# A change to a kernel

A Trainium2 kernel in raw Bass. Each change is traced through the code before it is run; then its result is given, and at the end why.

## The inputs

From the reference program:

~~~python
kernel_name = 'mk_vit_tower_cls_d1_tok_img768_r4_fd944c'
~~~

The reference program's inputs, by name, type and shape:

~~~text
x: float32 [16, 3, 96, 96]
cls_tok: float32 [1, 1, 192]
L0_tok_W: float32 [192, 3, 16, 16]
L0_tok_b: float32 [192]
L0_attn_W_q: float32 [192, 192]
L0_attn_W_k: float32 [192, 192]
L0_attn_W_v: float32 [192, 192]
L0_attn_W_o: float32 [192, 192]
L0_ffn_Wg: float32 [192, 8]
L0_ffn_bg: float32 [8]
L0_ffn_W1: float32 [8, 192, 768]
L0_ffn_b1: float32 [8, 768]
L0_ffn_W2: float32 [8, 768, 192]
L0_ffn_b2: float32 [8, 192]
~~~

## The kernel

This version passes the check below. Parts that the changes do not touch are left out, as marked.

~~~python
import concourse.bass as bass
from concourse import mybir
from contextlib import ExitStack, nullcontext
F32 = mybir.dt.float32
BF16 = mybir.dt.bfloat16
FP16 = mybir.dt.float16
F32R = mybir.dt.float32r
I32 = mybir.dt.int32
U32 = mybir.dt.uint32
ALU = mybir.AluOpType
ACT = mybir.ActivationFunctionType
AX = mybir.AxisListType
IMAGES = 16
SEQ = 37
GROUP = 3
TOK = GROUP * SEQ
N = IMAGES * SEQ
TILES = -(-N // TOK)
ROWS = [min(TOK, N - t * TOK) for t in range(TILES)]
D = 192
DA, DB = 128, D - 128
HEADS, HD = 12, 16
LH = 3
LD = LH * HD
HALF = 2 * LD
# ... lines 26 to 28 left out
E = 8
F = 768
FC = F // 128
EPS = 1e-5
BLK = 128
CAP = -(-N // BLK) * BLK
MAXB = CAP // BLK
SPARE = E * CAP
NB = (2 * N - E) // BLK + E
MINB = -(-2 * N // BLK)
C_TOK, C_GATE, C_IDX, C_X = 0, 1, 3, 3 + E
PAY = C_X + D
XIN = PAY + DB
# ... lines 42 to 61 stand in the diff
    n = mybir.dt.size(dt)
# ... lines 63 to 69 left out
        self.nc, self.at, self.end = nc, at, end
# ... lines 71 to 78 left out
def vit_block(nc, patches, w_tok, tok_rows, w_qkv, rope, packed_first, packed_rest, w1_a, w1_bb, w1_b, b1, w2,
              pad_rows, out):
    xs = nc.dram_tensor("dispatched", (SPARE + BLK, PAY), F32, kind="Internal").ap()
    ctx = ExitStack()
    with ctx:
        def sem(name):
            return ctx.enter_context(nc.semaphore(name))
        bank = [ctx.enter_context(nc.psum_tensor(f"bank{i}", [128, 512], F32)) for i in range(8)]
        slab = ctx.enter_context(nc.sbuf_tensor("slab", [128, (nc.sbuf_bytes_remaining - 64) // 4], F32))
        start = -(-(nc.sbuf_base - slab.shape[1] * 4) // 32) * 32
        top = nc.sbuf_base
        keep = Region(nc, start, top)
        first_pack = keep("first_pack", [128, words(FIRST_PARTS)])
        rest_pack = keep("rest_pack", [128, words(REST_PARTS)])
        def part(pack, parts, name):
            at = 0
            for other, (shape, dt) in parts.items():
                w = part_words(shape, dt)
                if other == name:
# ... lines 98 to 100 left out
                    flat = pack[0:shape[0], at:at + n * mybir.dt.size(dt) // 4]
                    return flat if dt == F32 else flat.bitcast(dt)
# ... lines 103 to 112 stand in the diff
        stats = keep("stats", [TOK, TILES, 6])
        mv = keep("mv", [TOK, TILES, 2])
# ... lines 115 to 120 stand in the diff
        hn2t = keep("hn2t", [HALF + 1, 2, 2, TOK])
        after_spent = keep.at
# ... lines 123 to 125 left out
        pay = keep("pay", [TOK, TILES, PAY])
# ... lines 127 to 129 left out
        gexp = keep("gexp", [TOK, TILES, 8])
        gsum = keep("gsum", [TOK, TILES])
        grec = keep("grec", [TOK, TILES])
# ... lines 133 to 140 stand in the diff
        table = keep("table", [128, NB])
        tablei = keep("tablei", [128, T_COLS], I32)
        spent = Region(nc, spent_at, after_spent)
        taken = spent("taken", [128, 3, BLK], F32R)
        y = spent("y", [BLK, 2, D])
        b1hi_sb = Region(nc, spent_at, after_spent)("b1hi_sb", [E, F], F32R)
        w_at = keep.at
# ... lines 148 to 167 stand in the diff
        y1 = moe("y1", [BLK, D])
# ... lines 169 to 174 stand in the diff
        qk = early("qk", [TOK, TILES, 2 * D])
        vp = early("vp", [TOK, TILES, QUADS, GROUP, PC])
        first = Region(nc, early.at, top)
# ... lines 178 to 182 left out
        second = Region(nc, early.at, first.at)
# ... lines 184 to 186 left out
        qs = second("qs", [HALF, 2, GROUP, LH, SEQ])
        ks = second("ks", [HALF, 2, 2, TOK])
# ... lines 189 to 194 stand in the diff
        ld_attn = sem("ld_attn")
# ... lines 196 to 202 left out
        hn_ready = sem("hn_ready")
# ... lines 204 to 213 left out
        qs_ready = sem("qs_ready")
        s_done = sem("s_done")
        less_ready = sem("less_ready")
# ... lines 217 to 227 left out
        gexp_ready = sem("gexp_ready")
        b2_split = sem("b2_split")
        chosen_ready = sem("chosen_ready")
        rank_done = sem("rank_done")
        row_ready = sem("row_ready")
        scattered = sem("scattered")
        out_first = sem("out_first")
        count_done = sem("count_done")
        table_ready = sem("table_ready")
# ... lines 237 to 245 left out
        b1_rows = sem("b1_rows")
        lo_dve = sem("lo_dve")
        lo_pool = sem("lo_pool")
        early_free = sem("early_free")
        xin_ld = [sem(f"xin_ld{b}") for b in range(2)]
        xt_done = sem("xt_done")
        xhi_ready = sem("xhi_ready")
        xlo_ready = sem("xlo_ready")
        gate_ready = sem("gate_ready")
# ... lines 255 to 261 left out
        y_ready = sem("y_ready")
# ... lines 263 to 269 stand in the diff
            return lambda b: engine.If(live > b) if b >= MINB else nullcontext()
        block = ctx.enter_context(nc.Block())
        @block.sync
        def _(sp):
# ... lines 274 to 303 left out
            sp.wait_ge(early_free, 1)
            for e in range(EARLY, E):
                load_raw(e)
# ... lines 307 to 324 stand in the diff
        def _(pool):
# ... lines 326 to 330 left out
            def split_w2(e):
                pool.wait_ge(w2_hi, e + 1)
                hl = we[:, e, W2_HL:WCOLS].rearrange("p (f c) -> p f c", c=2 * D)
                whole = raw[e][:, W2_HL:WCOLS].rearrange("p (f c) -> p f c", c=2 * D)
                nc.gpsimd.tensor_tensor(hl[:, :, D:2 * D], whole[:, :, D:2 * D], hl[:, :, 0:D], ALU.subtract)\
                    .then_inc(lo_pool, 1)
            def split_w1(e):
                pool.wait_ge(w1_hi, e + 1)
                nc.gpsimd.tensor_tensor(we[:, e, A_LO:A_LO + F], raw[e][:, A_LO:A_LO + F], we[:, e, A_HI:A_HI + F],
# ... lines 340 to 352 stand in the diff
                for j in range(2):
                    pool.indirect_dma_start(xs, bass.IndirectOffsetOnAxis(ap=rowu[0:n, t, j:j + 1], axis=0),
                                            pay[0:n, t, :], None).then_inc(scattered, 16)
            for s in range(2):
                pool.dma_start(out[N + s * BLK:N + s * BLK + BLK, :], pad_rows[:, s, C_X:PAY]).then_inc(added[s], 16)
# ... lines 358 to 364 left out
            for t in range(TILES):
                n = ROWS[t]
                pool.wait_ge(rope_ready, t + 1)
                nc.gpsimd.tensor_tensor(qk[0:n, t, :], ropec[0:n, t % 2, :], ropes[0:n, t % 2, :], ALU.add)\
                    .then_inc(qk_ready, 1)
# ... lines 370 to 376 stand in the diff
                    root(t, 1)
                    split_w2(t + 1)
# ... lines 379 to 382 left out
                if t == 5:
                    split_w1(5)
# ... lines 385 to 393 stand in the diff
            ends_at = [pool.value_load(tablei[0:1, T_END + s:T_END + s + 1], min_val=16 * (MINB // 2),
                                       max_val=8 * NB2 + 16) for s in range(2)]
# ... lines 396 to 408 left out
        def _(pe):
# ... lines 410 to 445 left out
            def fill(bk, times):
                for _ in range(times):
                    mm(bank[bk][:, 0:4 * 128], identh_sb[0:TOK, :],
                       onesh_sb[:, :].unsqueeze(1).to_broadcast([TOK, 4, 128]), start=True, stop=True)
# ... lines 450 to 470 left out
            def scores(t):
# ... lines 472 to 487 left out
                last.then_inc(s_done, 1)
            def probs_t(t):
                n = ROWS[t]
                if t >= 1:
# ... lines 492 to 497 stand in the diff
                last.then_inc(pt_done, 1)
            def values(t):
                n = ROWS[t]
                ni = n // SEQ
                if t == 0:
                    pe.wait_ge(ones_ready, 1)
                    pe.wait_ge(v_ready, TILES)
# ... lines 505 to 510 stand in the diff
                    last = mm(o[:, 0:ni, q % 2, :], pt[0:n, q, :], vp[0:n, t, q, 0:ni, :], start=True, stop=True)
                    if q % 2 == 1:
                        last.then_inc(pv_done, 1)
            def attended_t(t):
                ni = ROWS[t] // SEQ
                if t >= 1:
# ... lines 517 to 522 stand in the diff
                        c = f * TOK + SEQ * i
                        last = mm(bank[7][0:HALF, c:c + SEQ], am[:, f, i, :, :].rearrange("p g d -> p (g d)"), pick_sb[:, :],
                                  start=True, stop=True)
                last.then_inc(aot_done, 1)
            def out_project(t):
                n, b = ROWS[t], t % 2
                o = bank[7][0:n, 2 * TOK:2 * TOK + D]
                pe.wait_ge(aot_copied, t + 1)
                mm(o, ident_sb[0:n, 0:n], h[0:n, t, :], start=True, stop=False)
                for f in range(2):
                    last = mm(o, aot[:, b, f, 0:n], wo_sb[:, f, :], start=False, stop=(f == 1))
                last.then_inc(wo_done, 1)
            def gates_t(t):
                n = ROWS[t]
                pe.wait_ge(hn_ready, TILES + t + 1)
                if t >= 1:
                    pe.wait_ge(chosen_ready, t)
                tr(bank[5][0:HALF, 0:n], pay[0:n, t, C_X:C_X + HALF], ident_sb[0:n, 0:n])
                tr(bank[5][0:HALF, TOK:TOK + n], pay[0:n, t, C_X + HALF:PAY], ident_sb[0:n, 0:n])\
                    .then_inc(hnt_done, 1)
            def logits(t):
                n, b = ROWS[t], t % 2
                pe.wait_ge(hnt_copied, TILES + t + 1)
                if t == 0:
                    pe.wait_ge(ones_row, 1)
                    mm(bank[5][0:TOK, IO:IO + E], onesh_sb[0:1, 0:TOK], iota_sb, start=True, stop=True)
                o = bank[5][0:n, LG:LG + E]
                mm(o, hn2t[0:HALF, b, 0, 0:n], wg_sb[0:HALF, 0, :], start=True, stop=False)
                mm(o, hn2t[:, b, 1, 0:n], wg_sb[:, 1, :], start=False, stop=True).then_inc(lg_done, 1)
            def ranks(t):
# ... lines 553 to 572 stand in the diff
                    gates_t(i - 2)
                if i + 1 < TILES:
                    qk_t(i + 1)
                if i >= 1:
# ... lines 577 to 604 stand in the diff
                    if b >= 1:
                        pe.wait_ge(gelu_done, 2 * b - 1 + hf)
                    parts = ((xahi, A_HI), (xalo, A_HI), (xahi, A_LO), (xb1, B_HI), (xb2, B_LO))
                    for i, (x, c) in enumerate(parts):
                        rows = x.shape[0]
# ... lines 610 to 612 left out
            def hidden_t(b):
                for q, (f0, f1) in enumerate(((0, 4), (4, FC))):
                    pe.wait_ge(gelu_done, 2 * b + 2)
                    if b >= 1:
                        pe.wait_ge(htlo_ready, 2 * b - 1 + q)
                    for f in range(f0, f1):
                        last = tr(bank[3 + q][:, (f - f0) * 128:(f - f0) * 128 + 128], hid[:, f * 128:f * 128 + 128],
                                  ident_sb[:, :])
                    last.then_inc(ht_done, 1)
            def layer2(b, expert):
# ... lines 623 to 625 left out
                for f in range(FC):
# ... lines 627 to 629 left out
                    w = we[:, bass.ds(expert, 1), c:c + 2 * D].rearrange("p e c -> p (e c)")
# ... lines 631 to 653 stand in the diff
                    if b + 1 < NB:
# ... lines 655 to 662 left out
        def _(act):
# ... lines 664 to 679 left out
            def round_w1(e):
                act.wait_ge(w_raw[e], 64)
                fn(we[:, e, A_HI:A_HI + F], raw[e][:, A_LO:A_LO + F], ACT.Copy)
                fn(we[:, e, B_HI:B_HI + F], raw[e][:, B_HI:B_HI + F], ACT.Copy).then_inc(w1_hi, 1)
            def round_w2(e):
                act.wait_ge(w_raw[e], 64)
                hl = we[:, e, W2_HL:WCOLS].rearrange("p (f c) -> p f c", c=2 * D)
                whole = raw[e][:, W2_HL:WCOLS].rearrange("p (f c) -> p f c", c=2 * D)
                fn(hl[:, :, 0:D], whole[:, :, D:2 * D], ACT.Copy).then_inc(w2_hi, 1)
# ... lines 689 to 738 left out
            def copy_second(t):
# ... lines 740 to 742 left out
                    act.wait_ge(lg_done, t - 1)
# ... lines 744 to 749 stand in the diff
                fn(gexp[0:n, t, :], gmax[0:n, t, :], ACT.Exp, bias=gneg[0:n, t:t + 1],
                   accum_out=gsum[0:n, t:t + 1]).then_inc(gexp_ready, 1)
            copy_k(0)
            v_parts(TILES - 1)
            for i in range(TILES + 2):
# ... lines 755 to 764 left out
                if i < TILES:
# ... lines 766 to 791 stand in the diff
                    act.wait_ge(ht_done, 2 * b + q + 1)
                    if b >= 1:
                        act.wait_ge(l2_done, b)
                    fn(hthi[:, f0:f1, :], bank[3 + q][:, 0:(f1 - f0) * 128].rearrange("p (f s) -> p f s", s=128),
                       ACT.Copy).then_inc(hthi_ready, 1)
            def output_cross(b):
                act.wait_ge(l2_done, b + 1)
                act.wait_ge(gate_ready, b + 1)
                if b >= 1:
                    act.wait_ge(y_ready, b)
# ... lines 802 to 812 stand in the diff
                        with used(b + 1):
# ... lines 814 to 819 left out
        def _(dve):
            v = nc.vector
            steps = [0]
            def step(ins):
                steps[0] += 1
                ins.then_inc(dve_step, 1)
                dve.wait_ge(dve_step, steps[0])
# ... lines 827 to 831 left out
            def norm_apply(t, rnd):
# ... lines 833 to 835 left out
                if rnd == 0:
                    v.tensor_scalar(hn[0:n, t, :], h[0:n, t, :], mv[0:n, t, 0:1], rstd[0:n, c], ALU.subtract,
                                    ALU.mult).then_inc(hn_ready, 1)
# ... lines 839 to 844 stand in the diff
                v.tensor_tensor(we[:, e, A_LO:A_LO + F], raw[e][:, A_LO:A_LO + F], we[:, e, A_HI:A_HI + F],
                                ALU.subtract)
            def split_w1b(e):
                v.tensor_tensor(we[0:DB, e, B_LO:B_LO + F], raw[e][0:DB, B_LO:B_LO + F],
                                we[0:DB, e, B_HI:B_HI + F], ALU.subtract).then_inc(lo_dve, 1)
            def split_w1(e):
                split_w1a(e)
                split_w1b(e)
            for t in range(TILES + 1):
                if t < TILES:
# ... lines 855 to 858 left out
                    v.tensor_tensor(h[0:n, t, :], bank[t][0:n, 0:D], tokrows_sb[0:n, :], ALU.add).then_inc(h_copied, 1)
                    dve.wait_ge(h_copied, t + 1)
# ... lines 861 to 872 stand in the diff
                                       in1=b2_sb[:, :], op0=ALU.mult, op1=ALU.add).then_inc(b2_split, 1)
# ... lines 874 to 943 left out
            def choose(t):
# ... lines 945 to 949 left out
                v.tensor_reduce(gneg[0:n, t:t + 1], lg, AX.X, ALU.max, negate=True).then_inc(gneg_ready, 1)
                dve.wait_ge(gneg_ready, t + 1)
                step(v.max_index(idx, gmax[0:n, t, :], lg))
                v.tensor_tensor(chosen[0:n, t, :, :], bank[5][0:n, IO:IO + E].unsqueeze(1).to_broadcast([n, 2, E]),
# ... lines 954 to 968 stand in the diff
# ... lines 969 to 974 left out
            for i in range(TILES + 1):
# ... lines 976 to 981 left out
                if i == 0:
                    split_w1b(0)
# ... lines 984 to 1027 stand in the diff
            step(v.tensor_tensor(same[:, 1:NB], same[:, 1:NB], blockids_sb[:, NB2 + NB + 1:NB2 + 2 * NB], ALU.mult))
            v.tensor_tensor(tablei[:, T_TURN + 1:T_TURN + NB], blockids_sb[:, NB2 + 1:NB2 + NB], same[:, 1:NB],
# ... lines 1030 to 1047 stand in the diff
                                            op0=ALU.is_equal, op1=ALU.mult))
                v.tensor_tensor(gblk[:, b:b + 1], gsel[:, b % 2, 0:1], gsel[:, b % 2, 1:2], ALU.add)\
                    .then_inc(gate_ready, 1)
            def hidden_low(b):
                for q, (f0, f1) in enumerate(((0, 4), (4, FC))):
                    dve.wait_ge(hthi_ready, 2 * b + q + 1)
                    v.tensor_tensor(htlo[:, f0:f1, :],
                                    bank[3 + q][:, 0:(f1 - f0) * 128].rearrange("p (f s) -> p f s", s=128),
                                    hthi[:, f0:f1, :], ALU.subtract).then_inc(htlo_ready, 1)
            def output(b):
                dve.wait_ge(y1_ready, b + 1)
                if b >= 2:
# ... lines 1060 to 1071 stand in the diff
                        with used(b + 2):
# ... lines 1073 to 1078 left out
    rows = []
# ... lines 1080 to 1085 left out
    return np.ascontiguousarray(np.concatenate(rows, axis=1)).view(np.float32)
def constants(w_o, w_g, b_g, b2):
# ... lines 1088 to 1104 left out
    first = {"ident": np.eye(128), "image": img[:, None] == np.arange(GROUP)[None, :]}
    rest = {
# ... lines 1107 to 1110 left out
        "pick": key[None, :] == pos[:, None],
# ... lines 1112 to 1122 stand in the diff
        "expert_ids": np.concatenate([np.repeat([0.0, -1.0, 0.0], [E, E, 128 - 2 * E])[:, None], np.zeros((128, 1)),
# ... lines 1124 to 1138 left out
    x, cls_tok, wt, bt, wq, wk, wv, wo, wg, bg, w1, b1, w2, b2 = a
# ... lines 1140 to 1173 left out
~~~

## The check

Each version is built for the chip and then run in the instruction-level simulator with its race detector on. The run must end, and the outputs must be finite and agree with the reference within bounds. A version can fail by a data race, a semaphore race, a deadlock, NaN or inf, wrong values, a read of memory that it has not written, or a refusal by the build. The simulator fills memory that was never written with NaN and refuses most reads of bytes that still belong to an earlier tile. The race detector takes semaphore waits and drains, with what follows from them, as order. Queue order serves between TensorE's matmuls and transposes, except in the row-tile case below; on another engine it does not order a compute instruction's write after an earlier compute instruction's read, whatever the distance. It also counts as data races, when nothing orders them, two engines on one PSUM bank and 32-partition quadrant, reads included; two matmuls from different row tiles of one tiling mode into one bank and quadrant; and two Pool instructions in which different Q7 cores both read or both write the same 16 partitions, the cores being counted from each operand's start partition. A wait on an engine's compute instruction covers its earlier compute instructions. Most reads of SBUF or PSUM bytes last written under another tensor's name are refused, padding included.

## Change 1, to the kernel above

~~~diff
--- before.py
+++ after.py
@@ -42,20 +42,22 @@
 A_HI, A_LO, B_HI, B_LO, W2_HL = 0, F, 2 * F, 3 * F, 4 * F
 WCOLS = 4 * F + FC * 2 * D
 EARLY = 6
+GB = 2
 LG, IO, RK = 2 * TOK, 2 * TOK + E, 2 * TOK
 PC = LD + 1
-FILL_TABLE = 20
+FILL_PROBS, FILL_VALUES, FILL_ATTENDED, FILL_FIRST = 1, 1, 2, 6
 WPARTS = 3
 FH = F // 2
 NB2 = NB + NB % 2
-T_EXP, T_ROW, T_TURN, T_LIVE, T_END, T_COLS = 0, NB, 2 * NB, 3 * NB, 3 * NB + 1, 3 * NB + 3
+T_EXP, T_ROW, T_TURN, T_LIVE, T_END, T_NEED, T_COLS = 0, NB, 2 * NB, 3 * NB, 3 * NB + 1, 3 * NB + 3, 3 * NB + 4
 FIRST_PARTS = {"ident": ((128, 128), F32), "image": ((TOK, GROUP), F32)}
 REST_PARTS = {
     "ident_half": ((128, 128), BF16), "mask": ((TOK, SEQ + 1), BF16), "head_mask": ((HALF, LH), F32),
     "quad_mask": ((HALF, 2), F32), "pick": ((TOK, SEQ), F32), "w_o": ((HALF, 2, D), F32),
     "w_g": ((HALF + 1, 2, E), F32), "iota": ((1, E), BF16), "before": ((TOK, TOK + 1), BF16),
     "ones_half": ((TOK, 128), BF16), "tok_ids": ((TOK, TILES), U32), "row_base": ((1, E), BF16),
-    "steps": ((128, MAXB), F32), "lower8": ((128, E, E), F32), "block_ids": ((128, NB2 + 2 * NB), F32),
+    "steps": ((128, E, MAXB + GB), F32), "slots": ((TOK, GB, BLK), FP16), "rest_base": ((128, E), F32),
+    "row_ids": ((128, NB - GB), F32), "lower8": ((128, E, E), F32), "block_ids": ((128, NB2 + 2 * NB), F32),
     "b2": ((128, D), F32), "expert_ids": ((128, 2 + BLK), F32),
 }
 def part_words(shape, dt):
@@ -103,10 +105,12 @@
                 at += w
         ident_sb, image_sb = (part(first_pack, FIRST_PARTS, k) for k in FIRST_PARTS)
         (identh_sb, mask_sb, headmask_sb, quadmask_sb, pick_sb, wo_sb, wg_sb, iota_sb, before_sb, onesh_sb, tokids_sb,
-         rowbase_sb, steps_sb, lower8_sb, blockids_sb, b2_sb, expertids_sb) = \
+         rowbase_sb, steps_sb, slots_sb, restbase_sb, rowids_sb, lower8_sb, blockids_sb, b2_sb, expertids_sb) = \
             (part(rest_pack, REST_PARTS, k) for k in REST_PARTS)
         wo_sb = wo_sb.rearrange("p (f c) -> p f c", f=2)
         wg_sb = wg_sb.rearrange("p (f c) -> p f c", f=2)
+        steps_sb = steps_sb.rearrange("p (a b) -> p a b", a=E)
+        slots_sb = slots_sb.rearrange("p (a b) -> p a b", a=GB)
         lower8_sb = lower8_sb.rearrange("p (a b) -> p a b", a=E)
         b1lo_sb = keep("b1lo_sb", [E, F], F32R)
         h = keep("h", [TOK, TILES, D])
@@ -115,6 +119,7 @@
         veps = keep("veps", [TOK, TILES])
         rstd = keep("rstd", [TOK, TILES])
         nhalf = keep("nhalf", [128, 1])
+        minus = keep("minus", [128, 1])
         preload = keep("preload", [128, 1])
         spent_at = keep.at
         aot = keep("aot", [HALF, 2, 2, TOK])
@@ -133,8 +138,7 @@
         chosen = keep("chosen", [TOK, TILES, 2, E], BF16)
         b2hi_sb = keep("b2hi_sb", [128, D], F32R)
         b2hl_sb = keep("b2hl_sb", [128, D], F32R)
-        rowsel = keep("rowsel", [TOK, 2, 2, E])
-        rowf = keep("rowf", [TOK, TILES, 2])
+        rowsum = keep("rowsum", [TOK, TILES, GB])
         rowu = keep("rowu", [TOK, TILES, 2], U32)
         blocks = keep("blocks", [128, E])
         ends = keep("ends", [128, E])
@@ -148,20 +152,18 @@
         we = Region(nc, w_at, top)("we", [128, E, WCOLS], F32R)
         raw = [Region(nc, w_at + e * WCOLS * 4, top)(f"raw{e}", [128, WCOLS], F32) for e in range(E)]
         moe = Region(nc, w_at + E * WCOLS * 4, top)
+        scratch = Region(nc, moe.at, top)
         xin = moe("xin", [BLK, 2, XIN])
+        over = scratch("over", [128, E, MAXB + GB])
+        blocks8 = scratch("blocks8", [128, E, E])
+        passed = scratch("passed", [128, 2, NB - GB, E])
+        rest = scratch("rest", [128, E])
+        tmp_nb = scratch("tmp_nb", [128, 2, NB - GB])
+        assert scratch.at <= moe.at
         xahi = moe("xahi", [DA, BLK], F32R)
         xalo = moe("xalo", [DA, BLK], F32R)
         xb1 = moe("xb1", [128, BLK], F32R)
         xb2 = moe("xb2", [DB + 2, BLK], F32R)
-        scratch = Region(nc, moe.at, top)
-        over = scratch("over", [128, E, MAXB])
-        blocks8 = scratch("blocks8", [128, E, E])
-        passed = scratch("passed", [128, 2, NB, E])
-        rest = scratch("rest", [128, E])
-        same = scratch("same", [128, NB])
-        inuse = scratch("inuse", [128, NB2])
-        finals = scratch("finals", [128, 2])
-        tmp_nb = scratch("tmp_nb", [128, 2, NB])
         hid = moe("hid", [BLK, F])
         hthi = moe("hthi", [128, FC, BLK], F32R)
         htlo = moe("htlo", [128, FC, BLK], F32R)
@@ -169,6 +171,10 @@
         gsel = moe("gsel", [BLK, 2, 2])
         gblk = moe("gblk", [BLK, NB])
         tokblk = moe("tokblk", [BLK, NB], U32)
+        xgate = moe("xgate", [BLK, GB, C_IDX + 2])
+        same = moe("same", [128, NB])
+        inuse = moe("inuse", [128, NB2])
+        finals = moe("finals", [128, 2])
         early = Region(nc, w_at + EARLY * WCOLS * 4, top)
         wqkv_sb = early("wqkv_sb", [HALF, 2, 3 * D])
         rope_sb = early("rope_sb", [TOK, 2, D])
@@ -189,6 +195,11 @@
         probs = second("probs", [TOK, QUADS, TOK])
         pt = second("pt", [TOK, QUADS, TOK])
         am = second("am", [TOK, 2, GROUP, 2, LD])
+        xdup = second("xdup", [TOK, TILES, 2 * DB])
+        place = Region(nc, max(second.at, first.at), top)
+        place.at = second.at
+        place_oneh = place("oneh", [TOK, TILES, GB * BLK])
+        oneh = place_oneh
         ld_x = [sem(f"ld_x{t}") for t in range(TILES)]
         ld_w = [sem(f"ld_w{c}") for c in range(WPARTS)]
         ld_embed = sem("ld_embed")
@@ -263,7 +274,19 @@
         added = [sem(f"added{b}") for b in range(2)]
         turns_ready = sem("turns_ready")
         fixed = sem("fixed")
+        b1_rest = sem("b1_rest")
+        xg_ld = sem("xg_ld")
+        late_low = sem("late_low")
+        taken_first = sem("taken_first")
+        gathered = sem("gathered")
+        oneh_ready = sem("oneh_ready")
+        xdup_ready = sem("xdup_ready")
+        pool_step = sem("pool_step")
+        gated = sem("gated")
         dve_step = sem("dve_step")
+        def columns_of(b):
+            at, m = (b * BLK, GB * BLK) if b < GB else (0, BLK)
+            return slice(at, at + BLK), slice(m + at, m + at + BLK)
         def blocks_in_use(engine):
             engine.wait_ge(table_ready, 1)
             live = engine.value_load(tablei[0:1, T_LIVE:T_LIVE + 1], min_val=MINB, max_val=NB)
@@ -307,18 +330,22 @@
             for t in range(TILES - 2, TILES):
                 store_h(t)
             def load_block(b):
+                u = b - GB
                 row = sp.value_load(tablei[0:1, T_ROW + b:T_ROW + b + 1], min_val=0, max_val=SPARE)
-                if b >= 2:
-                    sp.wait_ge(xt_done, b - 1)
+                if u >= 2:
+                    sp.wait_ge(xt_done, u - 1)
                     sp.wait_ge(gate_ready, b - 1)
-                sp.dma_start(xin[:, b % 2, 0:PAY], xs[bass.ds(row, BLK), :]).then_inc(xin_ld[b % 2], 16)
-                sp.dma_start(xin[:, b % 2, PAY:XIN], xs[bass.ds(row, BLK), C_X + DA:PAY]).then_inc(xin_ld[b % 2], 16)
+                sp.dma_start(xin[:, u % 2, 0:PAY], xs[bass.ds(row, BLK), :]).then_inc(xin_ld[u % 2], 16)
+                sp.dma_start(xin[:, u % 2, PAY:XIN], xs[bass.ds(row, BLK), C_X + DA:PAY]).then_inc(xin_ld[u % 2], 16)
+            sp.wait_ge(table_ready, 1)
             sp.wait_ge(scattered, 32 * TILES)
-            sp.wait_ge(table_ready, 1)
-            load_block(0)
-            load_block(1)
+            load_block(GB)
+            for g in range(GB):
+                at = 1 + g * CAP
+                sp.dma_start(xgate[:, g, :], xs[at:at + BLK, 0:C_IDX + 2]).then_inc(xg_ld, 16)
+            load_block(GB + 1)
             used = blocks_in_use(sp)
-            for b in range(2, NB):
+            for b in range(GB + 2, NB):
                 with used(b):
                     load_block(b)
         @block.gpsimd
@@ -340,13 +367,23 @@
                                         ALU.subtract)
                 nc.gpsimd.tensor_tensor(we[0:DB, e, B_LO:B_LO + F], raw[e][0:DB, B_LO:B_LO + F],
                                         we[0:DB, e, B_HI:B_HI + F], ALU.subtract).then_inc(lo_pool, 1)
-            def bias_rows(e0, e1):
+            def bias_rows(e0, e1, signals):
                 if e1 > EARLY:
                     pool.wait_ge(early_free, 1)
-                pool.dma_start(we[DB:DB + 1, e0:e1, B_LO:B_LO + F], b1[e0:e1, :]).then_inc(b1_rows, 16)
-                pool.dma_start(we[DB + 1:DB + 2, e0:e1, B_LO:B_LO + F], b1lo_sb[e0:e1, :]).then_inc(b1_rows, 16)
+                pool.dma_start(we[DB:DB + 1, e0:e1, B_LO:B_LO + F], b1[e0:e1, :]).then_inc(signals, 16)
+                pool.dma_start(we[DB + 1:DB + 2, e0:e1, B_LO:B_LO + F], b1lo_sb[e0:e1, :]).then_inc(signals, 16)
+            def gates(t):
+                n = ROWS[t]
+                pool.wait_ge(gexp_ready, t + 1)
+                nc.gpsimd.tensor_tensor(grec[0:n, t:t + 1], gsum[0:n, t:t + 1], minus[0:n, :], ALU.pow)\
+                    .then_inc(pool_step, 1)
+                pool.wait_ge(pool_step, t + 1)
+                nc.gpsimd.tensor_tensor(pay[0:n, t, C_GATE:C_GATE + 2], gexp[0:n, t, 0:2],
+                                        grec[0:n, t:t + 1].to_broadcast([n, 2]), ALU.mult).then_inc(gated, 1)
             def dispatch(t):
                 n = ROWS[t]
+                gates(t)
+                pool.wait_ge(gated, t + 1)
                 pool.wait_ge(row_ready, t + 1)
                 if t == 0:
                     pool.wait_ge(padded, 32)
@@ -370,7 +407,7 @@
             pool.wait_ge(b1_hi, 1)
             nc.gpsimd.tensor_tensor(b1lo_sb[:, :], b1raw_sb[:, :], b1hi_sb[:, :], ALU.subtract).then_inc(b1_lo, 1)
             pool.wait_ge(b1_lo, 1)
-            bias_rows(0, EARLY)
+            bias_rows(0, EARLY, b1_rows)
             for t in range(TILES):
                 if t < 3:
                     split_w1(t + 1)
@@ -385,9 +422,10 @@
                 if t >= 3:
                     root(t, 1)
                     dispatch(t - 3)
-            bias_rows(EARLY, E)
+            bias_rows(EARLY, E, b1_rest)
             for t in range(TILES - 3, TILES):
                 dispatch(t)
+            split_w2(EARLY - 1)
             pool.wait_ge(out_first, 16 * TILES)
             used = blocks_in_use(pool)
             pool.wait_ge(turns_ready, 1)
@@ -492,6 +530,7 @@
                     pe.wait_ge(pt_copied, t)
                 else:
                     pe.wait_ge(v_ready, TILES - 1)
+                fill(2, 4 if t == 0 else FILL_PROBS)
                 pe.wait_ge(p_ready, t + 1)
                 for q in range(QUADS):
                     last = tr(bank[2][0:n, TOK * q:TOK * q + TOK], probs[:, q, 0:n], ident_sb[0:TOK, 0:TOK])
@@ -505,6 +544,7 @@
                     pe.wait_ge(hnt_copied, TILES)
                 else:
                     pe.wait_ge(am_ready, 2 * t)
+                fill(3, FILL_VALUES)
                 pe.wait_ge(pt_copied, t + 1)
                 for q in range(QUADS):
                     o = bank[3 + q // 2][0:TOK, 0:2 * GROUP * PC].rearrange("p (i g c) -> p i g c", g=2, c=PC)
@@ -517,6 +557,7 @@
                     pe.wait_ge(h2_ready, t)
                 else:
                     pe.wait_ge(rope_ready, TILES)
+                fill(7, FILL_ATTENDED)
                 for f in range(2):
                     pe.wait_ge(am_ready, 2 * t + f + 1)
                     for i in range(ni):
@@ -553,20 +594,35 @@
                 n = ROWS[t]
                 pe.wait_ge(chosen_ready, t + 1)
                 pe.wait_ge(ks_ready, min(TILES, t + 5))
-                if t >= 1:
+                if 1 <= t < TILES - 1:
                     pe.wait_ge(row_ready, t)
-                o = bank[1][0:n, RK:RK + E]
+                if t == TILES - 1:
+                    pe.wait_ge(qs_ready, TILES)
+                o = bank[1 if t < TILES - 1 else 6][0:n, RK:RK + E]
                 for j in range(2):
                     mm(o, before_sb[0:n, 0:n], chosen[0:n, t, j, :], start=(j == 0), stop=False)
                     for u in range(t):
                         mm(o, onesh_sb[0:ROWS[u], 0:n], chosen[0:ROWS[u], u, j, :], start=False, stop=False)
                 mm(o, onesh_sb[0:1, 0:n], rowbase_sb, start=False, stop=True).then_inc(rank_done, 1)
+            def gather(t):
+                n = ROWS[t]
+                m = GB * BLK
+                if t == 0:
+                    pe.wait_ge(less_ready, TILES)
+                    mm(bank[0][:, 0:2 * m], onesh_sb[:, :], before_sb[:, TOK:TOK + 1].to_broadcast([TOK, 2 * m]),
+                       start=True, stop=False)
+                pe.wait_ge(oneh_ready, t + 1)
+                pe.wait_ge(xdup_ready, t + 1)
+                mm(bank[0][:, 0:m], pay[0:n, t, C_X:C_X + DA], oneh[0:n, t, :], start=False, stop=False)
+                last = mm(bank[0][:, m:2 * m], xdup[0:n, t, :], oneh[0:n, t, :], start=False, stop=(t == TILES - 1))
+                if t == TILES - 1:
+                    last.then_inc(gathered, 1)
             pe.wait_ge(ld_rest, 16)
+            fill(0, 3)
             qk_t(0)
             project(TILES - 1)
-            for i in range(TILES + 1):
-                if i < TILES:
-                    scores(i)
+            for i in range(TILES):
+                scores(i)
                 if i >= 1:
                     attended_t(i - 1)
                 if i >= 2:
@@ -577,28 +633,37 @@
                     out_project(i - 1)
                 if i >= 2:
                     logits(i - 2)
-                if i < TILES:
-                    probs_t(i)
+                probs_t(i)
                 if i >= 3:
                     ranks(i - 3)
-                if i < TILES:
-                    values(i)
+                values(i)
+            attended_t(TILES - 1)
+            gates_t(TILES - 2)
+            ranks(TILES - 3)
+            gather(0)
+            out_project(TILES - 1)
+            logits(TILES - 2)
+            gather(1)
+            gather(2)
+            gates_t(TILES - 1)
             ranks(TILES - 2)
-            gates_t(TILES - 1)
+            gather(3)
             logits(TILES - 1)
             ranks(TILES - 1)
+            gather(4)
+            gather(5)
             for t in range(TILES):
                 for j in range(2):
-                    last = mm(bank[0][:, 0:E], onesh_sb[0:ROWS[t], :], chosen[0:ROWS[t], t, j, :],
+                    last = mm(bank[5][:, 0:E], onesh_sb[0:ROWS[t], :], chosen[0:ROWS[t], t, j, :],
                               start=(t == 0 and j == 0), stop=(t == TILES - 1 and j == 1))
             last.then_inc(count_done, 1)
-            pe.wait_ge(table_ready, 1)
+            fill(3, FILL_FIRST)
             def block_t(b):
-                pe.wait_ge(xin_ld[b % 2], 32 * (b // 2 + 1))
-                if b >= 1:
-                    pe.wait_ge(xlo_ready, b)
-                tr(bank[0][:, 0:BLK], xin[:, b % 2, C_X:C_X + DA], ident_sb[:, :])
-                tr(bank[0][:, BLK:2 * BLK], xin[:, b % 2, C_X + DA:XIN], ident_sb[:, :]).then_inc(xt_done, 1)
+                u = b - GB
+                pe.wait_ge(xin_ld[u % 2], 32 * (u // 2 + 1))
+                pe.wait_ge(xlo_ready, b)
+                tr(bank[0][:, 0:BLK], xin[:, u % 2, C_X:C_X + DA], ident_sb[:, :])
+                tr(bank[0][:, BLK:2 * BLK], xin[:, u % 2, C_X + DA:XIN], ident_sb[:, :]).then_inc(xt_done, 1)
             def layer1(b, expert):
                 pe.wait_ge(xlo_ready, b + 1)
                 for hf in range(2):
@@ -631,23 +696,38 @@
                     mm(o[:, 0:2 * D], hthi[:, f, :], w, start=(f == 0), stop=False)
                     w = we[:, bass.ds(expert, 1), c:c + D].rearrange("p e c -> p (e c)")
                     mm(o[:, 0:D], htlo[:, f, :], w, start=False, stop=False)
-                pe.wait_ge(gate_ready, b + 1)
+                if b < GB:
+                    pe.wait_ge(taken_first, b + 1)
+                else:
+                    pe.wait_ge(gate_ready, b + 1)
                 mm(o[:, 0:D], taken[:, b % 3, :], b2hl_sb[:, :], start=False, stop=True).then_inc(l2_done, 1)
             def expert_of(b):
                 return pe.value_load(tablei[0:1, T_EXP + b:T_EXP + b + 1], min_val=0, max_val=E - 1)
-            fill(3, FILL_TABLE)
-            pe.wait_ge(scattered, 32 * TILES)
             pe.wait_ge(early_free, 1)
-            block_t(0)
-            pe.wait_ge(lo_dve, 7)
-            pe.wait_ge(lo_pool, 9)
-            pe.wait_ge(b1_rows, 64)
+            pe.wait_ge(lo_dve, 2)
+            pe.wait_ge(lo_pool, 2)
+            pe.wait_ge(b1_rows, 32)
             pe.wait_ge(b2_split, 1)
-            expert = expert_of(0)
-            layer1(0, expert)
-            block_t(1)
+            layer1(0, 0)
+            for b in range(GB):
+                hidden_t(b)
+                if b + 1 < GB:
+                    layer1(b + 1, b + 1)
+                else:
+                    block_t(GB)
+                layer2(b, b)
+            pe.wait_ge(table_ready, 1)
+            pe.wait_ge(lo_dve, 4)
+            pe.wait_ge(lo_pool, 10)
+            pe.wait_ge(b1_rest, 32)
+            expert = expert_of(GB)
+            need = pe.value_load(tablei[0:1, T_NEED:T_NEED + 1], min_val=1, max_val=2)
+            pe.wait_ge(late_low, need)
+            layer1(GB, expert)
+            block_t(GB + 1)
+            pe.wait_ge(late_low, 2)
             used = blocks_in_use(pe)
-            for b in range(NB):
+            for b in range(GB, NB):
                 following = expert_of(b + 1) if b + 1 < NB else None
                 with used(b):
                     hidden_t(b)
@@ -744,6 +824,11 @@
                 fn(hn2t[0:HALF, b, :, 0:n],
                    bank[5][0:HALF, 0:2 * TOK].rearrange("p (f s) -> p f s", s=TOK)[:, :, 0:n], ACT.Copy)\
                     .then_inc(hnt_copied, 1)
+            def duplicate(t):
+                n = ROWS[t]
+                act.wait_ge(hn_ready, TILES + t + 1)
+                fn(xdup[0:n, t, :].rearrange("p (a c) -> p a c", a=2),
+                   pay[0:n, t, C_X + DA:PAY].unsqueeze(1).to_broadcast([n, 2, DB]), ACT.Copy).then_inc(xdup_ready, 1)
             def gate_exp(t):
                 n = ROWS[t]
                 act.wait_ge(gneg_ready, t + 1)
@@ -766,26 +851,26 @@
                     turned(i)
                 if i >= 2:
                     gate_exp(i - 2)
+                    duplicate(i - 2)
                 if i + 1 < EARLY:
                     round_w1(i + 1)
                     round_w2(i + 1)
-            for e in range(EARLY, E):
-                round_w2(e)
-                round_w1(e)
             def tokens_high(b):
-                act.wait_ge(xt_done, b + 1)
+                if b < GB:
+                    act.wait_ge(gathered, 1)
+                else:
+                    act.wait_ge(xt_done, b - GB + 1)
                 if b >= 1:
                     act.wait_ge(l1_done, 2 * b)
-                fn(xahi[:, :], bank[0][:, 0:BLK], ACT.Copy)
-                fn(xb1[:, :], bank[0][:, BLK:2 * BLK], ACT.Copy)
-                fn(xb2[0:DB, :], bank[0][0:DB, BLK:2 * BLK], ACT.Copy).then_inc(xhi_ready, 1)
+                xa, xb = columns_of(b)
+                fn(xahi[:, :], bank[0][:, xa], ACT.Copy)
+                fn(xb1[:, :], bank[0][:, xb], ACT.Copy)
+                fn(xb2[0:DB, :], bank[0][0:DB, xb], ACT.Copy).then_inc(xhi_ready, 1)
             def gelu(b, halves=(0, 1)):
                 for hf in halves:
                     act.wait_ge(l1_done, 2 * b + hf + 1)
                     if b >= 1:
                         act.wait_ge(ht_done, 2 * b)
-                    else:
-                        act.wait_ge(table_ready, 1)
                     fn(hid[:, hf * FH:hf * FH + FH], bank[1 + hf][:, 0:FH], ACT.Gelu).then_inc(gelu_done, 1)
             def hidden_high(b):
                 for q, (f0, f1) in enumerate(((0, 4), (4, FC))):
@@ -802,11 +887,24 @@
                 fn(y1[:, :], bank[6 + b % 2][:, D:2 * D], ACT.Copy, scale=gblk[:, b:b + 1]).then_inc(y1_ready, 1)
             fn(preload[:, :], nhalf[:, :], ACT.Gelu)
             tokens_high(0)
+            round_w2(EARLY)
             gelu(0, (0,))
             tokens_high(1)
             gelu(0, (1,))
+            hidden_high(0)
+            round_w1(EARLY)
+            gelu(1)
+            hidden_high(1)
+            tokens_high(2)
+            for e in range(EARLY + 1, E):
+                round_w1(e)
+                round_w2(e)
+            for b in range(GB):
+                output_cross(b)
+            gelu(GB)
+            tokens_high(GB + 1)
             used = blocks_in_use(act)
-            for b in range(NB):
+            for b in range(GB, NB):
                 with used(b):
                     hidden_high(b)
                     if b + 1 < NB:
@@ -839,6 +937,7 @@
                     return
                 v.tensor_scalar(pay[0:n, t, C_X:PAY], bank[7][0:n, 2 * TOK:2 * TOK + D], mv[0:n, t, 0:1], rstd[0:n, c], ALU.subtract,
                                 ALU.mult).then_inc(hn_ready, 1)
+            v.memset(minus[:, :], -1.0)
             v.memset(nhalf[:, :], -0.5).then_inc(fixed, 1)
             def split_w1a(e):
                 dve.wait_ge(w1_hi, e + 1)
@@ -861,12 +960,12 @@
                     norm_stats(t, h[0:n, t, :])
                 if t >= 1:
                     norm_apply(t - 1, 0)
-            def split_w2(e):
+            def split_w2(e, signals=lo_dve):
                 dve.wait_ge(w2_hi, e + 1)
                 hl = we[:, e, W2_HL:WCOLS].rearrange("p (f c) -> p f c", c=2 * D)
                 whole = raw[e][:, W2_HL:WCOLS].rearrange("p (f c) -> p f c", c=2 * D)
                 v.tensor_tensor(hl[:, :, D:2 * D], whole[:, :, D:2 * D], hl[:, :, 0:D], ALU.subtract)\
-                    .then_inc(lo_dve, 1)
+                    .then_inc(signals, 1)
             def split_b2():
                 dve.wait_ge(b2_hi, 1)
                 v.scalar_tensor_tensor(out=b2hl_sb[:, :], in0=b2hi_sb[:, :].bitcast(F32), scalar=expertids_sb[:, 0:1],
@@ -954,15 +1053,21 @@
                                 idx[:, 0:2].unsqueeze(2).to_broadcast([n, 2, E]), ALU.is_equal)\
                     .then_inc(chosen_ready, 1)
             def rows(t):
-                n, b = ROWS[t], t % 2
-                dve.wait_ge(gexp_ready, t + 1)
-                step(v.reciprocal(grec[0:n, t:t + 1], gsum[0:n, t:t + 1]))
-                v.tensor_scalar(pay[0:n, t, C_GATE:C_GATE + 2], gexp[0:n, t, 0:2], grec[0:n, t:t + 1], None, ALU.mult)
+                n = ROWS[t]
+                bk = bank[1 if t < TILES - 1 else 6]
+                rowsel = bk[0:n, RK + E:RK + 3 * E].rearrange("p (j e) -> p j e", e=E)
                 dve.wait_ge(rank_done, t + 1)
-                step(v.tensor_tensor(rowsel[0:n, b, :, :], chosen[0:n, t, :, :],
-                                     bank[1][0:n, RK:RK + E].unsqueeze(1).to_broadcast([n, 2, E]), ALU.mult))
-                step(v.tensor_reduce(rowf[0:n, t, :], rowsel[0:n, b, :, :], AX.X, ALU.add))
-                v.tensor_copy(rowu[0:n, t, :], rowf[0:n, t, :]).then_inc(row_ready, 1)
+                step(v.tensor_tensor(rowsel, chosen[0:n, t, :, :],
+                                     bk[0:n, RK:RK + E].unsqueeze(1).to_broadcast([n, 2, E]), ALU.mult))
+                v.tensor_reduce(rowsum[0:n, t, :], rowsel[:, :, 0:GB].rearrange("p j g -> p g j"), AX.X, ALU.add)
+                with nc.allow_low_precision("row numbers are whole and small"):
+                    v.tensor_reduce(rowu[0:n, t, :], rowsel, AX.X, ALU.add).then_inc(row_ready, 1)
+            def onehot(t):
+                n = ROWS[t]
+                dve.wait_ge(row_ready, t + 1)
+                v.tensor_tensor(oneh[0:n, t, :].rearrange("p (g s) -> p g s", g=GB), slots_sb[0:n, :, :],
+                                rowsum[0:n, t, :].unsqueeze(2).to_broadcast([n, GB, BLK]), ALU.is_equal)\
+                    .then_inc(oneh_ready, 1)
             dve.wait_ge(ld_rope, 16)
             rope(0)
             rope(1)
@@ -984,44 +1089,63 @@
                     split_b2()
                     dve.wait_ge(b1_lo, 1)
                     v.memset(hn2t[HALF:HALF + 1, :, 1, :], 1.0).then_inc(ones_row, 1)
-                    v.tensor_copy(pay[:, :, C_TOK].bitcast(U32), tokids_sb)
+                    v.tensor_copy(pay[:, :, C_TOK].bitcast(U32), tokids_sb).then_inc(late_low, 1)
                 if i == 1:
                     split_w2(0)
                 if i == TILES:
+                    onehot(0)
+                    onehot(1)
                     dve.wait_ge(aot_done, TILES)
                     v.memset(xb2[DB:DB + 2, :].bitcast(F32), 1.0).then_inc(early_free, 1)
+                    onehot(2)
                 if i >= 1:
                     second_stats(i - 1)
                 if i >= 2:
                     choose(i - 2)
-                if i >= 3:
+                if i >= 3 and i < TILES:
                     rows(i - 3)
                 if i >= 1:
                     norm_apply(i - 1, 1)
+            rows(TILES - 3)
+            onehot(TILES - 3)
             rows(TILES - 2)
-            split_w2(EARLY - 1)
             choose(TILES - 1)
+            onehot(TILES - 2)
             rows(TILES - 1)
+            onehot(TILES - 1)
+            for g in range(GB):
+                v.tensor_scalar(taken[:, g, :], expertids_sb[:, 2:2 + BLK], float(g), None, ALU.is_equal)\
+                    .then_inc(taken_first, 1)
+            v.tensor_copy(table[:, 0:GB], blockids_sb[:, 0:GB])
+            def tokens_low(b):
+                xa, xb = columns_of(b)
+                dve.wait_ge(xhi_ready, b + 1)
+                v.tensor_tensor(xalo[:, :], bank[0][:, xa], xahi[:, :], ALU.subtract)
+                v.tensor_tensor(xb1[DB:128, :], bank[0][DB:128, xb], xb1[DB:128, :], ALU.subtract)\
+                    .then_inc(xlo_ready, 1)
+            tokens_low(0)
             dve.wait_ge(count_done, 1)
-            step(v.tensor_tensor(over[:, :, :], bank[0][:, 0:E].unsqueeze(2).to_broadcast([128, E, MAXB]),
-                                 steps_sb[:, :].unsqueeze(1).to_broadcast([128, E, MAXB]), ALU.is_gt))
+            step(v.tensor_tensor(over[:, :, :], bank[5][:, 0:E].unsqueeze(2).to_broadcast([128, E, MAXB + GB]),
+                                 steps_sb, ALU.is_gt))
             step(v.tensor_reduce(blocks[:, :], over[:, :, :], AX.X, ALU.add))
-            v.tensor_scalar(rest[:, :], blocks[:, :], -float(BLK), float(CAP), ALU.mult, ALU.add)
+            v.scalar_tensor_tensor(out=rest[:, :], in0=blocks[:, :], scalar=-float(BLK), in1=restbase_sb, op0=ALU.mult,
+                                   op1=ALU.add)
             step(v.tensor_tensor(blocks8[:, :, :], lower8_sb[:, :, :],
                                  blocks[:, :].unsqueeze(1).to_broadcast([128, E, E]), ALU.mult))
             step(v.tensor_reduce(ends[:, :], blocks8[:, :, :], AX.X, ALU.add))
-            step(v.tensor_tensor(passed[:, 0, :, :], blockids_sb[:, 0:NB].unsqueeze(2).to_broadcast([128, NB, E]),
-                                 ends[:, :].unsqueeze(1).to_broadcast([128, NB, E]), ALU.is_ge))
+            step(v.tensor_tensor(passed[:, 0, :, :], blockids_sb[:, GB:NB].unsqueeze(2).to_broadcast([128, NB - GB, E]),
+                                 ends[:, :].unsqueeze(1).to_broadcast([128, NB - GB, E]), ALU.is_ge))
             step(v.tensor_tensor(passed[:, 1, :, :], passed[:, 0, :, :],
-                                 rest[:, :].unsqueeze(1).to_broadcast([128, NB, E]), ALU.mult))
+                                 rest[:, :].unsqueeze(1).to_broadcast([128, NB - GB, E]), ALU.mult))
             step(v.tensor_reduce(tmp_nb[:, :, :], passed[:, :, :, :], AX.X, ALU.add))
-            step(v.scalar_tensor_tensor(out=tmp_nb[:, 1, :], in0=blockids_sb[:, 0:NB], scalar=float(BLK),
-                                        in1=tmp_nb[:, 1, :], op0=ALU.mult, op1=ALU.add))
-            v.tensor_scalar(table[:, :], tmp_nb[:, 0, :], float(E - 1), None, ALU.min)
+            step(v.tensor_tensor(tmp_nb[:, 1, :], rowids_sb, tmp_nb[:, 1, :], ALU.add))
+            v.tensor_scalar(table[:, GB:NB], tmp_nb[:, 0, :], float(E - 1), None, ALU.min)
             v.tensor_copy(tablei[:, T_LIVE:T_LIVE + 1], ends[:, E - 1:E])
-            v.tensor_scalar(tablei[:, T_EXP:T_EXP + NB], tmp_nb[:, 0, :], float(E - 1), None, ALU.min)
-            v.tensor_scalar(tablei[:, T_ROW:T_ROW + NB], tmp_nb[:, 1, :], float(SPARE), None, ALU.min)\
+            v.tensor_scalar(tablei[:, T_NEED:T_NEED + 1], tmp_nb[:, 0, 0:1], float(E - 1), 1.0, ALU.is_ge, ALU.add)
+            v.tensor_scalar(tablei[:, T_EXP + GB:T_EXP + NB], tmp_nb[:, 0, :], float(E - 1), None, ALU.min)
+            v.tensor_scalar(tablei[:, T_ROW + GB:T_ROW + NB], tmp_nb[:, 1, :], float(SPARE), None, ALU.min)\
                 .then_inc(table_ready, 1)
+            tokens_low(1)
             dve.wait_ge(table_ready, 1)
             v.tensor_scalar(inuse[:, :], blockids_sb[:, 0:NB2], ends[:, E - 1:E], None, ALU.is_lt)
             step(v.tensor_tensor(same[:, 1:NB], table[:, 1:NB], table[:, 0:NB - 1], ALU.is_equal))
@@ -1030,18 +1154,16 @@
                             ALU.subtract)
             step(v.tensor_reduce(finals[:, :], inuse[:, :].rearrange("p (c s) -> p s c", s=2), AX.X, ALU.add))
             v.tensor_scalar(tablei[:, T_END:T_END + 2], finals[:, :], 16.0, 16.0, ALU.mult, ALU.add).then_inc(turns_ready, 1)
-            for e in range(EARLY, E):
-                split_w1(e)
-                split_w2(e)
-            def tokens_low(b):
-                dve.wait_ge(xhi_ready, b + 1)
-                v.tensor_tensor(xalo[:, :], bank[0][:, 0:BLK], xahi[:, :], ALU.subtract)
-                v.tensor_tensor(xb1[DB:128, :], bank[0][DB:128, BLK:2 * BLK], xb1[DB:128, :], ALU.subtract)\
-                    .then_inc(xlo_ready, 1)
             def block_gates(b):
-                x = xin[:, b % 2, :]
-                dve.wait_ge(xin_ld[b % 2], 32 * (b // 2 + 1))
-                v.tensor_scalar(taken[:, b % 3, :], expertids_sb[:, 2:2 + BLK], table[:, b:b + 1], None, ALU.is_equal)
+                if b < GB:
+                    x = xgate[:, b, :]
+                    dve.wait_ge(xg_ld, 16 * GB)
+                else:
+                    u = b - GB
+                    x = xin[:, u % 2, :]
+                    dve.wait_ge(xin_ld[u % 2], 32 * (u // 2 + 1))
+                    v.tensor_scalar(taken[:, b % 3, :], expertids_sb[:, 2:2 + BLK], table[:, b:b + 1], None,
+                                    ALU.is_equal)
                 v.tensor_copy(tokblk[:, b:b + 1], x[:, C_TOK:C_TOK + 1].bitcast(U32))
                 step(v.scalar_tensor_tensor(out=gsel[:, b % 2, :], in0=x[:, C_IDX:C_IDX + 2].bitcast(U32),
                                             scalar=table[:, b:b + 1], in1=x[:, C_GATE:C_GATE + 2],
@@ -1060,12 +1182,23 @@
                     dve.wait_ge(added[b % 2], 16 * (b // 2 + 1))
                 v.scalar_tensor_tensor(out=y[:, b % 2, :], in0=bank[6 + b % 2][:, 0:D], scalar=gblk[:, b:b + 1],
                                        in1=y1[:, :], op0=ALU.mult, op1=ALU.add).then_inc(y_ready, 1)
-            block_gates(0)
-            tokens_low(0)
-            block_gates(1)
-            tokens_low(1)
+            split_w2(EARLY)
+            hidden_low(0)
+            split_w1(EARLY)
+            hidden_low(1)
+            tokens_low(GB)
+            for b in range(GB + 1):
+                block_gates(b)
+            for e in range(EARLY + 1, E):
+                split_w1a(e)
+                split_w1b(e)
+                split_w2(e, late_low)
+            for b in range(GB):
+                output(b)
+            block_gates(GB + 1)
+            tokens_low(GB + 1)
             used = blocks_in_use(dve)
-            for b in range(NB):
+            for b in range(GB, NB):
                 with used(b):
                     hidden_low(b)
                     if b + 2 < NB:
@@ -1112,11 +1245,16 @@
         "w_o": w_o.T.reshape(2, HALF, D).transpose(1, 0, 2),
         "w_g": wg,
         "iota": np.arange(E)[None, :],
-        "before": np.arange(TOK)[:, None] < np.arange(TOK)[None, :],
+        "before": np.arange(TOK)[:, None] <= np.arange(TOK)[None, :],
         "ones_half": np.ones((TOK, 128)),
         "tok_ids": np.arange(TILES)[None, :] * TOK + np.arange(TOK)[:, None],
         "row_base": CAP * np.arange(E)[None, :],
-        "steps": np.tile(BLK * np.arange(MAXB), (128, 1)),
+        "steps": np.tile(np.array([[-1] * (GB if e == 0 else 0)
+                                   + [BLK * k for k in range(e < GB, MAXB)]
+                                   + [1e9] * (GB + (e < GB) - (GB if e == 0 else 0)) for e in range(E)])[None], (128, 1, 1)),
+        "slots": np.tile((1 + CAP * np.arange(GB)[:, None] + np.arange(BLK)[None, :])[None], (TOK, 1, 1)),
+        "rest_base": np.tile(CAP + BLK * GB * (np.arange(E) == 0) - BLK * (np.arange(E) == GB - 1), (128, 1)),
+        "row_ids": np.tile(1 + BLK * np.arange(1, NB - GB + 1), (128, 1)),
         "lower8": np.tile(np.tril(np.ones((E, E)))[None], (128, 1, 1)),
         "block_ids": np.tile(np.concatenate([np.arange(NB2), turn, np.full(NB, 16)]), (128, 1)),
         "b2": np.concatenate([b2, b2, np.zeros((128 - 2 * E, D), b2.dtype)]),
~~~

### Trace

**Step 1. The hunks in order.**
- Constants: `GB = 2`, four fill counts, a `T_NEED` column; parts `steps` [8,7], `slots`, `rest_base`, `row_ids`.
- Kept tensors: `minus` and `rowsum` are added; `rowsel` and `rowf` go.
- Regions: scratch moves under `xin`; `xgate`, `same`, `inuse`, `finals` go to the end of `moe`; `xdup` and `oneh` follow `am`.
- Ten semaphores; `columns_of`.
- SP: `load_block` uses `u = b - GB`; two `xgate` loads.
- Pool: gates by `pow`, `b1_rest`, `split_w2(5)`.
- PE: fills in banks 2, 3, 7 and 0; `ranks(5)` in bank 6; `gather` in bank 0; counts in bank 5; blocks 0 and 1 run with fixed experts.
- ACT: `duplicate`, and a new order of rounds and blocks.
- DVE: `rows` through PSUM, `onehot`, new table arithmetic, new order.
- Host: `before` becomes inclusive, with new constants.

**Step 2. Do the constants have their declared shapes?** N=592, CAP=640, MAXB=5, NB=17, MINB=10. `steps` for e=0 is 2+4+1=7, e=1 is 0+4+3=7, e≥2 is 5+2=7, so all match MAXB+GB. `row_ids` has 15 entries, which is NB-GB. `slots` reaches 768, exact in FP16. The host packing lines are left out.

**Step 3. Does the table name the right rows?** Let B0 = 2+(extra blocks of expert 0) and B1 = extra blocks of expert 1. Block 2 in expert 0 gives 1+128, its second block. Expert 1's first listed block is b=B0: 1+128(B0-1)+640+256-128·B0 = 769 = 1+640+128. For expert 2, b=B0+B1 gives 1281 = 1+2·640. All are right for ranks starting at 1, which `<=` produces. The last possible row is 5120, inside SPARE+128; unused blocks clamp to 5120..5247. Forcing blocks for experts 0 and 1 keeps the total at 17 or less: with one expert empty, 9+7+1=17.

**Step 4. Is the gather right?** `rowsum` is CAP·g+rank for a chosen expert and 0 otherwise, and slots start at 1, so zero never matches. Bank 0 takes m=256: columns 0:256 hold the first 128 features, 256:512 the doubled rest. `columns_of(0)` gives 0:128 and 256:384; `columns_of(1)` 128:256 and 384:512. The opening matmul of ones against column TOK of `before_sb` writes zeros if the pad column is zero. The declared width TOK+1 makes it part of the loaded pack; its host fill is unseen. One start covers the bank and all later matmuls accumulate.

**Step 5. Are the `rows` operands legal and ordered?** The product reads one PSUM input and SBUF `chosen`, and writes F32 to PSUM. `step` waits before the two reduces. The integer reduce is wrapped in `allow_low_precision`. Tile 4's `ranks` waits `row_ready` 4 before rewriting bank 1. Tile 5 uses bank 6 after `qs_ready` 6. Later `layer2(0)` writes bank 6 after `xlo_ready` 1, which DVE raises after `rows(5)`. No overlap remains.

**Step 6. Can the tail deadlock?** PE: attended(5), gates(4), ranks(3) needs row_ready 3, made at DVE i=5. gather(0) needs onehot(0), at DVE i=6 before its `aot_done` wait. out_project(5), logits(4), gather(1), gather(2): onehot(2) precedes `second_stats(5)`. gates(5) needs choose(4) and norm_apply(5), both possible. ranks(4) needs rows(3), gather(3) needs onehot(3), and choose(5) needs logits(5), which follows. ranks(5), then onehot(4) and gather(4); rows(5), onehot(5), gather(5). Everything advances.

**Step 7. Weight counts.** `lo_dve`: w1(0), w2(0) = 2, then w2(6), w1(6) = 4. `lo_pool` was 9, with w2(5) 10. Its first two are w1(1), w2(1), enough for block 1. `late_low` is 1 from the token copy and 2 from w2(7). `T_NEED` is 2 exactly when block 2 uses expert 7. `b1_rows` and `b1_rest` each reach 32.

**Step 8. First blocks.** PE hidden_t(0), layer1(1) needs xlo_ready 2; DVE `tokens_low(1)` follows table_ready, fed by count_done issued earlier. layer2(0) needs hidden_low(0), after w2(6) only. hidden_high(1) needs l2_done 1; block_t(2) needs xlo_ready 2. ACT rounds expert 7 before `output_cross(0)`, whose gate_ready 1 comes from block_gates(0) ahead of DVE's split of 7. gelu(2) needs ht_done 4; tokens_high(3) needs block_t(3), after layer1(2). Closed. `taken[0]` is rewritten for block 3 after `output(0)`, hence after l2_done 1.

**Step 9. Does scratch under `xin` race?** 56+64+240+8+30=398 words against 534. Its last reader carries `table_ready`, and SP waits that before `load_block(GB)`. The dropped `table_ready` wait in `gelu` guarded `hid`, which scratch no longer covers.

**Step 10. Are `xdup` and `oneh` hit by the load of experts 6 and 7, or by the `xb2` memset?** `early_free` fires before the gathers finish. Expert space is 2·5376=10752 words. Early takes 1152+384+2304+3528=7368; qs, ks, probs, pt, am add 2574, giving 9942, plus three left-out tensors. If those include `ropec` and `ropes` (768 each), `xdup` starts past 10752. `xb2` ends at 1048 words into `moe`; a third tensor of about 444 would clear it. The deciding lines are left out, so no overlap is shown. `hid`, `hthi` and `htlo` are written only after the gathers.

**Step 11. New fills.** Bank 2 follows `pt_copied`; bank 3 follows `am_ready, 2 * t`. Bank 7 is filled after `h2_ready, t` but before `am_ready`. It also covers columns 222:414, which `norm_apply(t-1, 1)` reads. The PSUM page of the Trainium skill makes same-bank access by two engines a collision. The increment of `h2_ready` is left out; it is safe if raised after that read. `fill(0, 3)` similarly rests on unseen bank-0 readers.

**Step 12. Pool gates.** `minus` is written before `fixed` by DVE. `pool_step` orders the power before the product, and `gated` orders it before the scatter. `row_ready` covers the rest of the payload. Rows leave in ranks from 1, and `xgate` reads 1..128 and 641..768 after `scattered` 192.

**Step 13. Turns.** `same` compares neighbouring blocks only. Blocks 0, 1, 2 carry experts 0, 1, then 0 or later, so unequal neighbours keep the full turn. `T_EXP` entries 0 and 1 are no longer loaded by PE.

**Step 14. Weighing.** No printed line yields a fault. The riskiest access is the bank 7 fill, closed by `pe.wait_ge(h2_ready, t)` if that signal follows the DVE read; next is the placement of `xdup`. The forecast is a pass, with a PSUM race as the main alternative.

Verdict before the run: it passes the check (chance of passing: 68 in 100).

### Result

The version passed the check. It also gave the right result on a Trainium2 chip.

## Why change 1 passed

A near version failed with a semaphore race:

~~~text
SemaphoreRace: PE (I-1551) waits for semaphore $168 b1_rows >= 32, which can be met by Pool (I-584) (incremented it to 16), Pool (I-585) (incremented it to 32) and also by Pool (I-659) (incremented it to 48), Pool (I-660) (incremented it to 64): on hardware the wait may pass after either.
~~~

From that version to this one:

~~~diff
--- before.py
+++ after.py
@@ -275,4 +275,5 @@
         turns_ready = sem("turns_ready")
         fixed = sem("fixed")
+        b1_rest = sem("b1_rest")
         xg_ld = sem("xg_ld")
         late_low = sem("late_low")
@@ -367,9 +368,9 @@
                 nc.gpsimd.tensor_tensor(we[0:DB, e, B_LO:B_LO + F], raw[e][0:DB, B_LO:B_LO + F],
                                         we[0:DB, e, B_HI:B_HI + F], ALU.subtract).then_inc(lo_pool, 1)
-            def bias_rows(e0, e1):
+            def bias_rows(e0, e1, signals):
                 if e1 > EARLY:
                     pool.wait_ge(early_free, 1)
-                pool.dma_start(we[DB:DB + 1, e0:e1, B_LO:B_LO + F], b1[e0:e1, :]).then_inc(b1_rows, 16)
-                pool.dma_start(we[DB + 1:DB + 2, e0:e1, B_LO:B_LO + F], b1lo_sb[e0:e1, :]).then_inc(b1_rows, 16)
+                pool.dma_start(we[DB:DB + 1, e0:e1, B_LO:B_LO + F], b1[e0:e1, :]).then_inc(signals, 16)
+                pool.dma_start(we[DB + 1:DB + 2, e0:e1, B_LO:B_LO + F], b1lo_sb[e0:e1, :]).then_inc(signals, 16)
             def gates(t):
                 n = ROWS[t]
@@ -407,5 +408,5 @@
             nc.gpsimd.tensor_tensor(b1lo_sb[:, :], b1raw_sb[:, :], b1hi_sb[:, :], ALU.subtract).then_inc(b1_lo, 1)
             pool.wait_ge(b1_lo, 1)
-            bias_rows(0, EARLY)
+            bias_rows(0, EARLY, b1_rows)
             for t in range(TILES):
                 if t < 3:
@@ -422,5 +423,5 @@
                     root(t, 1)
                     dispatch(t - 3)
-            bias_rows(EARLY, E)
+            bias_rows(EARLY, E, b1_rest)
             for t in range(TILES - 3, TILES):
                 dispatch(t)
@@ -719,5 +720,5 @@
             pe.wait_ge(lo_dve, 4)
             pe.wait_ge(lo_pool, 10)
-            pe.wait_ge(b1_rows, 64)
+            pe.wait_ge(b1_rest, 32)
             expert = expert_of(GB)
             need = pe.value_load(tablei[0:1, T_NEED:T_NEED + 1], min_val=1, max_val=2)
~~~

The easiest place to break was the bias rows. The old kernel had one wait, `pe.wait_ge(b1_rows, 64)`, on the full total of four DMAs of 16. PE now runs blocks 0 and 1 early behind `pe.wait_ge(b1_rows, 32)`, which must mean that the pair from `bias_rows(0, EARLY, ...)` has landed.

In the near version both pairs raised `b1_rows`. The message lists Pool I-584 and I-585 (to 16 and 32) and I-659 and I-660 (to 48 and 64) as able to meet PE's wait for 32. Pool waits for `early_free` before the second pair, but on no completion of the first.

The cure is `bias_rows(EARLY, E, b1_rest)` with `pe.wait_ge(b1_rest, 32)`: each wait is now the full total of its own pair. The rule is in the message, and the Trainium skill's DMA page agrees: engines finish independently, and DMAs in flight on one semaphore can fill each other's count. Early block 0 or 1 could then have used bias rows that had not landed; on a chip, not run.

The trace in hindsight. The forecast was right, but the deciding risk was only counted. Step 7 says "`b1_rows` and `b1_rest` each reach 32", which is true, and never asks whether the late pair could meet the early wait.

Step 1 is false: "Ten semaphores". The hunk adds nine besides the existing `dve_step`: `b1_rest`, `xg_ld`, `late_low`, `taken_first`, `gathered`, `oneh_ready`, `xdup_ready`, `pool_step`, `gated`.

Steps 2 and 4 (host packing), 10 (left-out tensors, with a guessed 444 words) and 11 (where `h2_ready` rises, bank 0 readers) rested on unseen lines. The pass settles these doubts for the checked run; the chip gave the right result too.

To carry over. When a change adds an earlier, smaller wait on a semaphore that several DMAs raise, check that no later DMA can be in flight and supply part of that count; if one can, order it after the wait or after the increments that the wait counts, or give each separately awaited group its own semaphore.
